# A change to a kernel

A Trainium2 kernel in raw Bass. Each change is traced through the code before it is run; then its result is given, and at the end why.

## The inputs

From the reference program:

~~~python
kernel_name = 'mk_xattn_ffn_d2_seqx_r4_003c7b'
~~~

The reference program's inputs, by name, type and shape:

~~~text
x: float32 [16, 112, 256]
ctx_512: float32 [16, 375, 128]
L0_xattn_Wq: float32 [256, 256]
L0_xattn_Wkv: float32 [512, 128]
L0_xattn_Wo: float32 [256, 256]
L0_ffn_router_w: float32 [8, 256]
L0_ffn_w1: float32 [8, 512, 256]
L0_ffn_b1: float32 [8, 512]
L0_ffn_w2: float32 [8, 256, 512]
L0_ffn_b2: float32 [8, 256]
L1_xattn_ln1_g: float32 [256]
L1_xattn_ln1_b: float32 [256]
L1_xattn_ln2_g: float32 [256]
L1_xattn_ln2_b: float32 [256]
L1_xattn_a1_wq: float32 [16, 256, 32]
L1_xattn_a1_wk: float32 [16, 256, 32]
L1_xattn_a1_wv: float32 [16, 256, 32]
L1_xattn_a1_li1_w: float32 [512, 256]
L1_xattn_a1_li1_b: float32 [256]
L1_xattn_a1_lnx_g: float32 [256]
L1_xattn_a1_lnx_b: float32 [256]
L1_xattn_a1_lny_g: float32 [256]
L1_xattn_a1_lny_b: float32 [256]
L1_xattn_a1_ln3_g: float32 [256]
L1_xattn_a1_ln3_b: float32 [256]
L1_xattn_a1_li2_w: float32 [256, 1024]
L1_xattn_a1_li2_b: float32 [1024]
L1_xattn_a1_li3_w: float32 [1024, 256]
L1_xattn_a1_li3_b: float32 [256]
L1_xattn_a2_wq: float32 [16, 256, 32]
L1_xattn_a2_wk: float32 [16, 128, 32]
L1_xattn_a2_wv: float32 [16, 128, 32]
L1_xattn_a2_li1_w: float32 [512, 256]
L1_xattn_a2_li1_b: float32 [256]
L1_xattn_a2_lnx_g: float32 [256]
L1_xattn_a2_lnx_b: float32 [256]
L1_xattn_a2_lny_g: float32 [128]
L1_xattn_a2_lny_b: float32 [128]
L1_xattn_a2_ln3_g: float32 [256]
L1_xattn_a2_ln3_b: float32 [256]
L1_xattn_a2_li2_w: float32 [256, 1024]
L1_xattn_a2_li2_b: float32 [1024]
L1_xattn_a2_li3_w: float32 [1024, 256]
L1_xattn_a2_li3_b: float32 [256]
L1_ffn_Wg: float32 [256, 8]
L1_ffn_w1: float32 [256, 1024]
L1_ffn_w2: float32 [1024, 256]
~~~

## The kernel

This version passes the check below. Parts that the changes do not touch are left out, as marked.

~~~python
from contextlib import ExitStack
import numpy as np
import concourse.bass as bass
from concourse import mybir
from concourse.alu_op_type import AluOpType as ALU
F32 = mybir.dt.float32
U32 = mybir.dt.uint32
ACT = mybir.ActivationFunctionType
AX = mybir.AxisListType
P = 128
B, S, C = 16, 112, 256
L, D = 375, 128
LK = 125
NK = L // LK
CB = C // P
# ... lines 16 to 19 left out
        self.sem = follows.sem if follows else nc.alloc_semaphore(name)
        self.base = follows.base + follows.items * follows.per * follows.step if follows else 0
        self.per, self.step, self.items = per, step, items
# ... lines 23 to 29 left out
def pipelined(eng, body, items, ahead=0, behind=0, peel=0):
# ... lines 31 to 33 left out
    for it in range(-ahead, first):
# ... lines 35 to 38 left out
    for it in range(last, items + behind):
        body(it)
def has(item, items=B):
    return not isinstance(item, int) or 0 <= item < items
def is_first(item):
    return isinstance(item, int) and item == 0
def is_item(item, which):
    return isinstance(item, int) and item == which
# ... lines 47 to 50 left out
        it = item - self.jobs[index][0]
# ... lines 52 to 58 left out
def constants():
    p = np.arange(P)
    idle = E * ROOM + P * (p[:, None] - (TILES - IDLE)) * 1.0
    parts = dict(
# ... lines 63 to 65 left out
        before=(p[:, None] < p[None, :]) * 1.0,
        after=(p[:, None] > p[None, :S]) * 1.0,
        powm=np.full((P, 1), -0.5), eps=np.full((P, 1), EPS),
        down=np.tile(E - np.arange(float(E)), (P, 1)),
        region=np.tile(float(ROOM) * np.arange(E), (P, 1)),
        tile_row=np.tile(LAYERS[:, None] * P + ROOM * np.arange(E), (P, 1, 1)).reshape(P, -1) * 1.0,
        tile_far=(LAYERS[:, None] * P + ROOM * np.arange(E)).reshape(1, -1) - idle,
# ... lines 73 to 79 left out
E, F0, TOP = 8, 512, 2
TILES = B * S * TOP // P + E - 1
ROOM = B * S + P
IDLE = TILES - B * S * TOP // P
LATE = 2
SLOTS = E * ROOM + IDLE * P
# ... lines 86 to 111 left out
def program(nc, t, out):
    te, ve, ae, ge, se = nc.tensor, nc.vector, nc.scalar, nc.gpsimd, nc.sync
    with ExitStack() as ctx:
        def sb(name, shape, dt=F32):
            return ctx.enter_context(nc.sbuf_tensor(name, shape, dt))
        X = sb("X", [S, B, C])
# ... lines 118 to 139 left out
        wq0, wk0, wv0, wo0 = carve(first, (P, CB, C), (P, 1, C), (P, 1, C), (P, CB, C))
        rows = dict(zip(ROWS, carve(first, *[(S, C)] * len(ROWS))))
        w1e, w2e, b1e, b2e, zeros, w1r = carve(arena, (P, E, CB, F0), (P, E, F0 // P, C), (P, E, F0 // P), (P, E, C), (P, 8, C),
                                             (P, UNROLL, CB, F0))
        psum = ctx.enter_context(nc.psum_tensor("psum", [P, 8, 512], F32))
# ... lines 145 to 161 left out
        c_blank = Counter(nc, "blank", B, 16)
        c_zero, c_fill, c_tails = Counter(nc, "zero"), Counter(nc, "fill", 1, 16), Counter(nc, "tails", E, 16)
        s_we = Counter(nc, "we", 2 + 2 * B, 16)
        def gate():
            ve.memset(junk[:, word("vector")], 0.0)
        def pool_gate():
            ge.tensor_tensor(junk2[:, word("gpsimd")], k["eps"][0:1, :], k["eps"][0:1, :], ALU.add)
# ... lines 169 to 173 left out
        class Norm:
# ... lines 175 to 201 left out
            def power(self, b):
                r, n = self.rows, self.blocks
                ge.wait_ge(*self.c_mv(b))
                if self.twice:
                    pool_gate()
                    ge.tensor_scalar(self.veps, self.mv[:, :, 1], 1.0 + EPS, EPS * EPS, ALU.mult,
                                     ALU.add).then_inc(self.c_rs.sem, 1)
                else:
                    ge.tensor_tensor(self.veps, self.mv[:, :, 1], k["eps"][0:r, :].broadcast_to([r, n]),
                                     ALU.add).then_inc(self.c_rs.sem, 1)
# ... lines 212 to 214 left out
                ge.tensor_tensor(self.rstd, self.veps, k["powm"][0:r, :].broadcast_to([r, n]),
                                 ALU.pow).then_inc(self.c_rs.sem, 1)
            def apply(self, b, src, dst):
                ve.wait_ge(*self.c_rs(b))
                for n in range(self.blocks):
                    a, d = (src[:, n, :], dst[:, n, :]) if self.blocks > 1 else (src, dst)
                    ins = ve.tensor_scalar(d, a, self.mv[:, n, 0:1], self.rstd[:, n:n + 1],
                                           ALU.subtract, ALU.mult)
                ins.then_inc(self.c_xh.sem, 1)
        def transpose_blocks(src, n, rows_, bank=None):
# ... lines 225 to 229 left out
        def psum_rows(n, width, bank=None):
            return (psM if bank is None else bank)[:, 0:n * width].rearrange("p (n w) -> p n w", n=n)
        class Cross:
            def __init__(self, tag, dh, wq, wk, wv, by_act, ctx_step=16, follows=None):
# ... lines 234 to 236 left out
                (self.Q, self.KT, self.Vx, self.PT, self.xh, self.xT, self.OT, self.ctxT, self.cx, self.cxh,
                 self.Rs) = carve(
                    work, (P, 4, S), (P, n, L), (LK, 2000), (LK, 2, 12, S), (S, C), (P, CB, S), (P, n, S),
# ... lines 240 to 274 left out
            def row_max(self, b, p):
                r = 2 * (p % 2)
                ve.wait_ge(*self.s(b, p + 1))
                ve.tensor_reduce(nmax[:, 2 * p:2 * p + 2], psS[0:S, r:r + 2, 0:L],
                                 AX.X, ALU.max, negate=True).then_inc(self.mx.sem, 1)
            def numerators(self, b, p):
# ... lines 281 to 283 left out
                for i in range(2):
                    r = 2 * (p % 2) + i
                    ae.activation(self.Pr[:, 2 * (p % 4) + i, :], psS[0:S, r, 0:L], ACT.Exp,
                                  bias=nmax[:, 2 * p + i:2 * p + i + 1],
                                  accum_out=sums[:, bass.ds(b * H + self.head(p // 2, r), 1)]).then_inc(self.e.sem, 1)
            def third(self, u):
                if u in self.BY_ACT:
                    return self.pta, self.BY_ACT.index(u) + 1
                return self.ptv, u + 1 - sum(x < u for x in self.BY_ACT)
            def transpose_numerators(self, b, u, bank):
                g, third = divmod(u, 3)
                te.wait_ge(*self.e(b, 4 * g + third + 2))
                for i in range(4):
                    r, kb = divmod(4 * third + i, NK)
# ... lines 298 to 300 left out
            def copy_transposed(self, b, u, bank):
                g, third = divmod(u, 3)
# ... lines 303 to 306 left out
                dst = self.PT[:, g % 2, 4 * third:4 * third + 4, :]
# ... lines 308 to 312 left out
            def weigh_values(self, b, g):
                c, way = self.place(g)
                for counter, k_ in {x: n for x, n in map(self.third, range(3 * g, 3 * g + 3))}.items():
# ... lines 316 to 351 left out
            def reciprocals(self, b):
# ... lines 353 to 355 left out
                ve.reciprocal(rsum[:, :], sums[:, bass.ds(b * H, H)]).then_inc(self.rcp.sem, 1)
            def spread_reciprocals(self, b):
# ... lines 358 to 361 left out
                ge.tensor_copy(self.Rs[0:S, 0:H * self.dh].rearrange("p (h d) -> p h d", h=H),
                               rsum[:, :].unsqueeze(2).broadcast_to([S, H, self.dh])).then_inc(self.sp.sem, 1)
# ... lines 364 to 370 left out
            def divide(self, b, done):
# ... lines 372 to 375 left out
                ve.tensor_tensor(self.OT, psO[:, 0:self.chunks * S].rearrange("p (c s) -> p c s", c=self.chunks),
                                 self.RT, ALU.mult).then_inc(self.on.sem, 1)
        x0 = Cross("a0", 16, wq0, wk0, wv0, [2, 5, 8, 11])
        wo_p, res0 = x0.c("wo"), x0.c("res")
        n0, nr = Norm("n0"), Norm("nr")
        xr, xTr = carve(wa1[:, 1024:1536], (S, C), (P, CB, S))
# ... lines 382 to 389 left out
        def copy_queries0(b, c, bank):
# ... lines 391 to 393 left out
            ve.tensor_tensor(x0.Q.rearrange("p (w c) s -> p c w s", w=2)[:, c, :, :],
                             bank[:, 0:S].unsqueeze(1).broadcast_to([P, 2, S]),
                             k["mask0"].unsqueeze(2).broadcast_to([P, 2, S]), ALU.mult).then_inc(x0.q.sem, 1)
# ... lines 397 to 405 left out
        def project_o0(b, bank):
            te.wait_ge(*x0.on(b))
            for cb in range(CB):
                ins = te.matmul(bank[0:S, 0:C], x0.OT[:, cb, :], wo0[:, cb, :], start=cb == 0, stop=cb == CB - 1)
            ins.then_inc(wo_p.sem, 1)
        def add_residual0(b, bank):
            ve.wait_ge(*wo_p(b))
            ve.tensor_tensor(X[:, b, :], bank[0:S, 0:C], X[:, b, :], ALU.add).then_inc(res0.sem, 1)
# ... lines 414 to 425 left out
            ve.tensor_copy(lg, bank[0:S, 0:E]).then_inc(rlv.sem, 1)
        lg, m_1, cand0, cm0, lg_2, m_2, chosen, both, pos0, next_slot, prod0, posk0 = carve(
            LG[:, :, :].rearrange("s b e -> s (b e)"), (S, E), (S, 1), (S, E), (S, 1), (S, E), (S, 1), (S, E),
            (S, TOP, E), (S, E), (S, E), (S, TOP, E), (S, TOP))
        slot = sb("slot", [S, TOP, B])
        idx_all = sb("idx", [S, TOP, B], U32)
        idx_b, idx_z = sb("idx_b", [S, TOP, 1], U32), sb("idx_z", [S, TOP, 1], U32)
        slots_x, slots_y = t["slots_x"], t["slots_y"]
        xs0, xsz = carve(wa1[:, 1536:2048], (S, C), (S, C))
        c_xs, c_rank, c_vz = Counter(nc, "xs"), Counter(nc, "rank"), Counter(nc, "values_zero")
        c_pick, c_slot = Counter(nc, "pick", 11), Counter(nc, "slot", 6)
        c_sc = Counter(nc, "scatter", TOP, 16)
        def keep_rows(b):
            ge.wait_ge(*nr.c_xh(b))
            if c_sc.due(b - 1) and not is_item(b, B - 1):
                ge.wait_ge(*c_sc(b - 1))
            pool_gate()
            ge.tensor_copy(xsz if is_item(b, B - 1) else xs0, xr).then_inc(c_xs.sem, 1)
        def pick(b, which):
            def step(n, ins):
                ins.then_inc(c_pick.sem, 1)
                ve.wait_ge(*c_pick(b, n))
            m, src = ((m_1, lg), (m_2, lg_2))[which]
            n = 5 * which
            if which == 0:
                ve.wait_ge(*rlv(b))
                if c_slot.due(b - 1):
                    ve.wait_ge(*c_slot(b - 1))
            step(n + 1, ve.tensor_reduce(m, src, AX.X, ALU.max))
            step(n + 2, ve.scalar_tensor_tensor(cand0, src, m, k["down"][0:S, :], ALU.is_equal, ALU.mult))
            step(n + 3, ve.tensor_reduce(cm0, cand0, AX.X, ALU.max))
            step(n + 4, ve.tensor_tensor(both[:, which, :], cand0, cm0.broadcast_to([S, E]), ALU.is_equal))
            if which == 0:
                step(n + 5, ve.scalar_tensor_tensor(lg_2, both[:, 0, :], -3.0e38, lg, ALU.mult, ALU.add))
            else:
                step(n + 5, ve.tensor_tensor(chosen, both[:, 0, :], both[:, 1, :], ALU.add))
                ve.tensor_tensor(p12[:, 1, bass.ds(b, 1)], m_2, m_1, ALU.subtract).then_inc(c_pick.sem, 1)
        def rank(b, bank):
            te.wait_ge(*c_pick(b, 10))
            te.matmul(bank[0:S, 0:E], k["before"][0:S, 0:S], chosen, start=True, stop=True)
            te.matmul(bank[0:S, E:2 * E], k["ones"][0:S, 0:S], chosen, start=True, stop=True).then_inc(c_rank.sem, 1)
        def assign_slots(b, bank):
            def step(n, ins):
                ins.then_inc(c_slot.sem, 1)
# ... lines 470 to 486 stand in the diff
            pool_gate()
            idx, rows_x = (idx_z, xsz) if is_item(b, B - 1) else (idx_b, xs0)
            for n in range(TOP):
                ge.indirect_dma_start(slots_x, bass.IndirectOffsetOnAxis(ap=idx[:, n, :], axis=0),
                                      rows_x, None).then_inc(c_sc.sem, 16)
        def transpose_router(b, bank):
            te.wait_ge(*nr.c_xh(b))
            transpose_blocks(xr, CB, S, bank).then_inc(rt.sem, 1)
# ... lines 495 to 501 stand in the diff
        def quads_back(it, g, n):
            return (it, g - n) if g >= n else (it - 1, g - n + 4)
        def transpose_third(x, ring, b, u):
            x.transpose_numerators(b, u, ring.place("t%d" % u, b))
        def copy_third(x, ring, b, u):
            x.copy_transposed(b, u, ring.bank("t%d" % u))
        def a0_tensor(it):
            if is_first(it + 1):
                te.wait_ge(*s_w0(0))
            for g in range(4):
                bt, gt = quads_back(it, g, 1)
                bv, gv = quads_back(it, g, 2)
                if has(it):
                    x0.scores(it, 2 * g)
                    x0.scores(it, 2 * g + 1)
                if has(bv):
                    x0.weigh_values(bv, gv)
                if has(bt):
                    transpose_third(x0, ring0, bt, 3 * gt)
                if g == 0 and has(it):
                    x0.queries(it, 1, ring0.place("q1", it))
                if g == 1 and has(it):
                    x0.values(it, 1, ring0.place("v1", it))
                if g == 2 and has(it - 1):
                    project_o0(it - 1, ring0.place("out", it - 1))
                if g == 3 and has(it + 1):
                    x0.values(it + 1, 0, ring0.place("v0", it + 1))
                if has(bt):
                    transpose_third(x0, ring0, bt, 3 * gt + 1)
                if g == 0 and has(it - 2):
                    logits0(it - 2, ring0.place("logits", it - 2))
                if g == 2 and has(it - 2):
                    rank(it - 2, ring0.place("rank", it - 2))
                if g == 3 and has(it + 1):
                    x0.queries(it + 1, 0, ring0.place("q0", it + 1))
                if has(bt):
                    transpose_third(x0, ring0, bt, 3 * gt + 2)
                if g == 0 and has(it - 1):
                    x0.transpose_reciprocals(it - 1, ring0.place("r", it - 1))
                if g == 1 and has(it + 1):
                    transpose_rows0(it + 1, ring0.place("x", it + 1))
                if g == 2 and has(it + 1):
                    x0.keys(it + 1, 0, ring0.place("k0", it + 1))
# ... lines 545 to 566 left out
        def a0_vector(it):
            for g in range(4):
# ... lines 569 to 571 left out
                if g == 0 and has(it + 1):
                    if is_first(it):
                        ve.wait_ge(*s_x1(0))
                    if is_item(it, 1):
                        ve.wait_ge(*s_x2(0))
                    if not is_first(it + 1):
                        n0.statistics(it + 1, X[:, it + 1, :])
# ... lines 579 to 584 left out
                    copy_queries0(it, 1, ring0.bank("q1"))
                if g == 1 and has(it):
                    copy_values0(it, 1, ring0.bank("v1"))
                if g == 2 and has(it - 1):
                    add_residual0(it - 1, ring0.bank("out"))
                if g == 3 and has(it + 1):
                    copy_values0(it + 1, 0, ring0.bank("v0"))
                if has(bt):
                    copy_third(x0, ring0, bt, 3 * gt + 1)
                if g == 0 and has(it - 2):
                    copy_logits0(it - 2, ring0.bank("logits"))
                if g == 2 and has(it - 2) and not is_item(it, B):
                    assign_slots(it - 2, ring0.bank("rank"))
                if g == 3 and has(it + 1):
                    copy_queries0(it + 1, 0, ring0.bank("q0"))
                if g == 0 and has(it + 1):
                    if x0.xt.due(it):
                        ve.wait_ge(*x0.xt(it))
                    n0.apply(it + 1, X[:, it + 1, :], x0.xh)
                if g == 0 and has(it - 2):
                    pick(it - 2, 0)
                if g == 1 and has(it - 1):
                    x0.divide(it - 1, wo_p)
                if g == 1 and has(it - 2):
                    pick(it - 2, 1)
                if g == 2 and has(it - 1):
                    ve.wait_ge(*res0(it - 1))
                    nr.statistics(it - 1, X[:, it - 1, :])
                if g == 3 and has(it - 1):
                    if rt.due(it - 2):
                        ve.wait_ge(*rt(it - 2))
                    if c_xs.due(it - 2):
                        ve.wait_ge(*c_xs(it - 2))
                    nr.apply(it - 1, X[:, it - 1, :], xr)
                if g == 3 and is_item(it, B):
                    assign_slots(it - 2, ring0.bank("rank"))
        def a0_gpsimd(it):
            if has(it - 1):
                x0.spread_reciprocals(it - 1)
            if has(it + 1):
                n0.power(it + 1)
            if has(it - 1):
                nr.power(it - 1)
            if has(it - 2):
# ... lines 629 to 634 stand in the diff
                    se.wait_ge(*x0.vp(it))
                se.dma_start(x0.ctxT, t["ctxT"][it + 1, :, :]).then_inc(x0.ctx.sem, 16)
            if is_first(it + 1):
                se.dma_start(X[:, 2:B, :], t["x"][2:B, :, :].rearrange("b s c -> s b c")).then_inc(s_x2.sem, 16)
            if has(it):
                se.dma_start(w1e.rearrange("p e n m -> p (e n) m")[:, it, :],
# ... lines 641 to 651 stand in the diff
            def __call__(self, ins):
                ins.then_inc(self.c.sem, 1)
                self.n += 1
                return self.n
            def settle(self):
                self.eng.wait_ge(self.c.sem, self.n)
        over_e = lambda a: a.unsqueeze(2).broadcast_to([S, B, E])
        (eq, cand, oh1, oh2, lg2, prod, cm, m1, m2) = carve(work, *[(S, B, E)] * 6, *[(S, B)] * 3)
        n_ = len(LAYERS) * E
        over, count, order, match, found = carve(wa1[:, 2048:3072], (S, n_), (S, n_), (S, n_), (40, 2, n_), (40, 2))
        eid_row, tail = sb("eid_row", [1, 80], U32), sb("tail", [1, E], U32)
        eid, rowid = eid_row[0:1, 0:40], eid_row[0:1, 40:80]
        c_ee, c_idx, c_tl, c_routed = (Counter(nc, x) for x in ("ee", "idx", "tail", "routed"))
        c_found, c_turned = Counter(nc, "found"), Counter(nc, "turned")
        chain = Chain("route", ve)
        def top_two(step):
            iota8 = k["tile_expert"][0:S, 0:E].unsqueeze(1).broadcast_to([S, B, E])
            src = LG[:, :, :]
            for m, oh in ((m1, oh1), (m2, oh2)):
                step(ve.tensor_reduce(m, src, AX.X, ALU.max))
                step(ve.tensor_tensor(eq, src, over_e(m), ALU.is_equal))
                step(ve.scalar_tensor_tensor(cand, eq, -100.0, iota8, ALU.mult, ALU.add))
                step(ve.tensor_reduce(cm, cand, AX.X, ALU.min))
                step(ve.tensor_tensor(oh, cand, over_e(cm), ALU.is_equal))
                if oh is oh1:
                    step(ve.scalar_tensor_tensor(lg2, oh1, -3.0e38, LG[:, :, :], ALU.mult, ALU.add))
                    src = lg2
        def route_vector():
            def step(ins):
                chain(ins)
                chain.settle()
            if c_slot.due(B - 1):
                ve.wait_ge(*c_slot(B - 1))
            one = k["tile_next"][0:40, :]
            step(ve.tensor_tensor(over.rearrange("s (i e) -> s i e", e=E),
                                  next_slot.unsqueeze(1).broadcast_to([S, len(LAYERS), E]),
                                  k["tile_row"][0:S, :].rearrange("s (i e) -> s i e", e=E), ALU.is_gt))
            step(ve.tensor_tensor_scan(count, k["ones"][0:S, 0:n_], over, 0.0, ALU.mult, ALU.add))
            step(ve.tensor_tensor(order, count, over, ALU.mult))
            chain(ve.scalar_tensor_tensor(match[:, 0, :], order[0:40, :], one, k["tile_expert"][0:40, :],
                                          ALU.is_equal, ALU.mult))
            step(ve.scalar_tensor_tensor(match[:, 1, :], order[0:40, :], one, k["tile_far"][0:40, :],
                                         ALU.is_equal, ALU.mult))
            step(ve.tensor_reduce(found, match, AX.X, ALU.add))
            ve.tensor_tensor(found[:, 1:2], found[:, 1:2], k["tile_idle"][0:40, :], ALU.add).then_inc(c_found.sem, 1)
# ... lines 697 to 704 left out
        def route_tokens():
            def step(ins):
                chain(ins)
                chain.settle()
# ... lines 709 to 711 left out
            step(ve.tensor_scalar(p12[:, 0, :], p12[:, 1, :], 1.0, None, ALU.add))
            step(ve.reciprocal(p12[:, 0, :], p12[:, 0, :]))
            ve.tensor_tensor(p12[:, 1, :], p12[:, 0, :], p12[:, 1, :], ALU.mult).then_inc(c_routed.sem, 1)
# ... lines 715 to 718 left out
        def zero_tails(eng):
            eng.wait_ge(*c_tl(0))
            n = LATE * S + P
            for e in range(E):
                at = eng.value_load(tail[0:1, e:e + 1], min_val=0, max_val=E * ROOM - n)
                eng.dma_start(slots_x[bass.ds(at, n), :].rearrange("(p r) c -> p r c", r=4),
                              zeros[0:n // 4, 0:4, :]).then_inc(c_tails.sem, 16)
        XA, XO, hT, hid, wq2, wk2, wv2, a2_li1, a2_li2, a2_li3, f1w, f2w = carve(
            arena, (S, B, C), (S, B, C), (P, CB, B * S), (P, FB, GS), (P, CB, 512), (P, 1, 512), (P, 1, 512),
            (P, 4, C), (P, CB, F1), (P, FB, C), (P, CB, F1), (P, FB, C))
        wq1, wk1, wv1, a1_li1, a1_li2, a1_li3 = carve(
            wa1, (P, CB, 512), (P, CB, 512), (P, CB, 512), (P, 4, C), (P, CB, F1), (P, FB, C))
# ... lines 731 to 733 left out
        xg, xgT, hT_, yg = carve(work, (P, R, C), (P, R, CB, P), (P, R, F0 // P, P), (P, R, C))
# ... lines 735 to 738 left out
        def expert(eng, j):
            return eng.value_load(eid[0:1, bass.ds(j, 1)], min_val=0, max_val=E - 1)
        def tile_row(j):
            return se.value_load(rowid[0:1, bass.ds(j, 1)], min_val=0, max_val=SLOTS - P)
        def m_load(j, r, it):
            at = tile_row(j)
            if isinstance(j, int) and j == 0:
                if c_sc.due(B - 1):
                    se.wait_ge(*c_sc(B - 1))
                se.wait_ge(*c_tails(0))
                se.wait_ge(*c_fill(0))
            if m_gt.due(j - R):
                se.wait_ge(*m_gt(j - R))
            se.dma_start(xg[:, r, :], slots_x[bass.ds(at, P), :]).then_inc(m_ld[r].sem, 16)
# ... lines 753 to 759 left out
        def m_copy_x(j, r, it):
# ... lines 761 to 763 left out
            ae.activation(xgT[:, r, :, :], psGT[:, 0:C].rearrange("p (n w) -> p n w", n=CB), ACT.Copy).then_inc(m_gtv.sem, 1)
        def m_weights(j, r, it):
            e = expert(ve, j)
            if isinstance(j, int) and j == 0:
                ve.wait_ge(*s_we(0))
# ... lines 769 to 781 left out
        def m_gelu(j, r, it):
# ... lines 783 to 786 left out
            for fb in range(F0 // P):
                ins = ae.activation(hT_[:, r, fb, :], psH[:, r, fb * P:(fb + 1) * P], ACT.Gelu,
                                    bias=b1e[:, e, fb:fb + 1])
            ins.then_inc(m_gl.sem, 1)
        def m_down(j, r, it):
# ... lines 792 to 796 left out
            for fb in range(n):
                ins = te.matmul(psY[:, 0:C], hT_[:, r, fb, :], w2e[:, e, fb, :], start=fb == 0, stop=fb == n - 1)
            ins.then_inc(m_y.sem, 1)
        def m_bias_down(j, r, it):
# ... lines 801 to 804 left out
            ve.tensor_tensor(yg[:, r, :], psY[:, 0:C], b2e[:, e, :], ALU.add).then_inc(m_yg.sem, 1)
        def m_store(j, r, it):
            at = tile_row(j)
            if is_item(j, 0):
                se.wait_ge(*c_blank(0))
            se.wait_ge(*m_yg(j))
            se.dma_start(slots_y[bass.ds(at, P), :], yg[:, r, :]).then_inc(m_st[r].sem, 16)
        def load_a1(step):
            if step == 0:
                se.wait_ge(*c_routed(0))
            for n in ((0, 1, 2, 3), (4, 5, 6, 7))[step] if step < 2 else (step + 6,):
                if n < len(ROWS):
                    se.dma_start(rows[ROWS[n]], t["rows"][n, :].partition_broadcast(S)).then_inc(s_rows.sem, 16)
                else:
                    name, dst = (("wq", wq1), ("wk", wk1), ("wv", wv1), ("li1", a1_li1), ("li2", a1_li2),
                                 ("li3", a1_li3))[n - len(ROWS)]
                    se.dma_start(dst, t["a1_" + name].rearrange("(n p) m -> p n m", p=P)).then_inc(s_wa1.sem, 16)
# ... lines 822 to 834 left out
        def moe_tensor(it):
            for u in range(R):
# ... lines 837 to 842 left out
                if is_item(it, TILES // R) and u < 2:
# ... lines 844 to 850 left out
                if is_item(it, TILES // R - 1) and u == R - 2:
                    te.wait_ge(*m_gtv(TILES - 1))
                    u_xtr(0, ring1.place("x", 0))
        def moe_scalar(it):
            for u in range(R):
# ... lines 856 to 861 left out
                if is_item(it, TILES // R - 1) and u == R - 2:
                    u_xcopy(0, ring1.bank("x"))
        def moe_vector(it):
            last = TILES // R - 1
            for u in range(R):
                j, r, turn_ = tile_of(it, u, -1)
                if is_item(it, last) or is_item(it, last - 1) and u >= R - 2:
# ... lines 869 to 873 left out
                if is_first(it) and u == 1:
# ... lines 875 to 879 left out
        c_gf = [Counter(nc, f"gather{b}", TOP, 16) for b in range(FRONT)]
        c_g, c_cmb, c_ib = Counter(nc, "gather", TOP, 16), Counter(nc, "combine", TOP), Counter(nc, "idx_b")
        yk, yk1 = carve(work[:, 9024:10048], (S, TOP, C), (S, TOP, C))
        yk0, = carve(arena[:, 25632:26144], (S, TOP, C))
# ... lines 884 to 888 left out
        def gather(b):
            if isinstance(b, int) and b <= FRONT + 1:
# ... lines 891 to 893 left out
                for n in range(TOP):
                    ge.indirect_dma_start(yks[min(b, FRONT - 1)][:, n, :], None, slots_y,
                                          bass.IndirectOffsetOnAxis(ap=idx_all[:, n, b:b + 1], axis=0)).then_inc(
# ... lines 897 to 900 left out
            ge.tensor_copy(idx_b[:, :, :], idx_all[:, :, bass.ds(b, 1)]).then_inc(c_ib.sem, 1)
            ge.wait_ge(*c_ib(b - FRONT - 2))
            pool_gate()
            for n in range(TOP):
                ge.indirect_dma_start(yk[:, n, :], None, slots_y,
                                      bass.IndirectOffsetOnAxis(ap=idx_b[:, n, :], axis=0)).then_inc(c_g.sem, 16)
        def gathered(b):
            return c_gf[b](0) if isinstance(b, int) and b < FRONT else c_g(b - FRONT)
        def combine(b):
            rows_y = yks[b] if isinstance(b, int) and b < FRONT else yk
            for n in range(TOP):
# ... lines 912 to 915 left out
                ve.scalar_tensor_tensor(X[:, b, :], rows_y[:, n, :], p12[:, n, bass.ds(b, 1)], X[:, b, :],
                                        ALU.mult, ALU.add).then_inc(c_cmb.sem, 1)
        HB = 512 // P
        XH = lambda cb: slice(cb * P, (cb + 1) * P)
        class Residual:
# ... lines 921 to 924 left out
            def affine(self, b):
                ge.wait_ge(*self.norm.c_xh(b))
                ge.tensor_tensor(self.xs, self.xb, rows[self.ln + "_g"], ALU.mult).then_inc(self.xa.sem, 1)
                ge.wait_ge(*self.xa(b, 1))
                pool_gate()
                ge.tensor_tensor(XA[:, b, :], self.xs, rows[self.ln + "_b"], ALU.add).then_inc(self.xa.sem, 1)
                self.bias(b)
            def scale(self, eng, b):
                if is_first(b):
# ... lines 934 to 937 left out
                eng.tensor_tensor(self.xs, self.xb, rows[self.ln + "_g"], ALU.mult).then_inc(self.xa.sem, 1)
                eng.wait_ge(*self.xa(b, 1))
                eng.tensor_tensor(XA[:, b, :], self.xs, rows[self.ln + "_b"], ALU.add).then_inc(self.xa.sem, 1)
            def bias(self, b):
                ge.wait_ge(*self.xa(b, 2))
                pool_gate()
                ge.tensor_tensor(XO[:, b, :], XA[:, b, :], rows[self.pre + "_li1_b"], ALU.add).then_inc(self.xa.sem, 1)
            def finish(self, b, norm3):
                ge.wait_ge(*norm3.c_xh(b))
                pool_gate()
                ge.tensor_tensor(XO[:, b, :], XO[:, b, :], XA[:, b, :], ALU.add).then_inc(self.fin.sem, 1)
                ge.wait_ge(*self.fin(b, 1))
                pool_gate()
                ge.tensor_tensor(XO[:, b, :], XO[:, b, :], rows[self.pre + "_li3_b"], ALU.add).then_inc(self.fin.sem, 1)
                if self.pre == "a2":
                    ge.wait_ge(*self.fin(b, 2))
                    pool_gate()
                    ge.tensor_tensor(XO[:, b, :], XO[:, b, :], X[:, b, :], ALU.add).then_inc(self.fin.sem, 1)
        def affine_copy(dst, src, g, b_, cb):
            return ae.activation(dst, src, ACT.Identity, bias=b_[:, cb:cb + 1], scale=g[:, cb:cb + 1])
        Pr1, PT1, OT1, Rs1, xh3 = carve(
            work[:, 0:5120], (S, 4, 4, S), (S, 4, 4, S), (P, 4, S), (P, 512), (S, C))
        Q1, KT1, V1, xh1, xTq, xTy, xb1, xs1 = carve(
            work[:, 6400:9024], (P, 4, S), (P, 4, S), (S, 512), (S, C), (P, CB, S), (P, CB, S), (S, C), (S, C))
# ... lines 962 to 979 left out
        def u_max(b, half):
            ve.wait_ge(*u_s(b))
            ve.tensor_reduce(nmax[:, 8 * half:8 * half + 8].rearrange("p (r c) -> p r c", r=2),
                             psS[0:S, 2 * half:2 * half + 2, 0:4 * S].rearrange("p r (c s) -> p r c s", c=4),
                             AX.X, ALU.max, negate=True).then_inc(u_mx.sem, 1)
        def u_exp(b, r):
# ... lines 986 to 988 left out
            for c_ in range(4):
                ae.activation(Pr1[:, r, c_, :], psS[0:S, r, c_ * S:(c_ + 1) * S], ACT.Exp,
                              bias=nmax[:, 4 * r + c_:4 * r + c_ + 1],
                              accum_out=sums[:, bass.ds(b * H + 4 * c_ + r, 1)]).then_inc(u_e.sem, 1)
# ... lines 993 to 997 left out
        def u_mask(b, r, bank):
# ... lines 999 to 1001 left out
            ve.tensor_tensor(PT1[:, r, :, :], bank[0:S, 0:4 * S].rearrange("p (c s) -> p c s", c=4),
                             k["after"][0:S, :].unsqueeze(1).broadcast_to([S, 4, S]), ALU.mult).then_inc(u_pt.sem, 1)
# ... lines 1004 to 1014 left out
        def u_recip(b):
# ... lines 1016 to 1018 left out
            ve.reciprocal(rsum[:, :], sums[:, bass.ds(b * H, H)]).then_inc(u_rcp.sem, 1)
        def u_spread(b):
# ... lines 1021 to 1024 left out
            ge.tensor_copy(Rs1[0:S, :].rearrange("p (h d) -> p h d", h=H),
                           rsum[:, :].unsqueeze(2).broadcast_to([S, H, 32])).then_inc(u_sp.sem, 1)
# ... lines 1027 to 1032 left out
        def u_divide(b):
# ... lines 1034 to 1037 left out
            ve.tensor_tensor(OT1, psO[:, 0:4 * S].rearrange("p (c s) -> p c s", c=4), RT1, ALU.mult).then_inc(u_on.sem, 1)
# ... lines 1039 to 1070 left out
        def u_qcopy(b, half, bank):
# ... lines 1072 to 1074 left out
            ve.tensor_scalar(Q1[:, 2 * half:2 * half + 2, :], psum_rows(2, S, bank), 32.0 ** -0.5,
                             None, ALU.mult).then_inc(u_q.sem, 1)
# ... lines 1077 to 1081 left out
        def project_out(OT_, w, copied, counter):
            def action(b, bank=psM):
                te.wait_ge(*copied(b))
                for cb in range(HB):
                    ins = te.matmul(bank[0:S, 0:C], OT_[:, cb, :], w[:, cb, :], start=cb == 0, stop=cb == HB - 1)
                ins.then_inc(counter.sem, 1)
            return action
        def add_out(li, res, counter):
            def action(b, bank=psM):
                ve.wait_ge(*li(b))
                ve.wait_ge(*res.xa(b))
                ve.tensor_tensor(XO[:, b, :], bank[0:S, 0:C], XO[:, b, :], ALU.add).then_inc(counter.sem, 1)
# ... lines 1094 to 1099 left out
        def copy_h(done, tag, counter):
            def action(b, bank=psM):
                ae.wait_ge(*done(b))
                for cb in range(CB):
                    ins = affine_copy(hT[:, cb, bass.ds(b * S, S)], bank[:, cb * S:(cb + 1) * S],
# ... lines 1105 to 1107 left out
        ring1 = Ring(li=(-1, u_xo, 1), q0=(1, u_q, 1), t0=(0, u_pt, 1), q1=(1, u_q, 2), t1=(0, u_pt, 2),
                     k=(1, u_k, 1), t2=(0, u_pt, 3), t3=(0, u_pt, 4), h=(-1, u_htv, 1), r=(0, u_rv, 1),
# ... lines 1110 to 1113 left out
        def early_up1(it, which, f):
            if is_item(it, which):
# ... lines 1116 to 1118 left out
        def early_act1(it, which, f):
            if is_item(it, which):
                f_1.act(0, f)
        def a1_tensor(it):
# ... lines 1123 to 1142 left out
            if has(it):
                u_transpose(it, 2, ring1.place("t2", it))
                u_transpose(it, 3, ring1.place("t3", it))
# ... lines 1146 to 1174 left out
        def rows1_statistics(b):
            ve.wait_ge(*c_cmb(b))
            nB.statistics(b, X[:, b, :])
        def rows1_apply(b):
            if r1.xa.due(b - 1, 1):
                ve.wait_ge(*r1.xa(b - 1, 1))
            nB.apply(b, X[:, b, :], xb1)
# ... lines 1182 to 1188 left out
        def a1_front_vector(it, u):
            if is_item(it, -1) and u == R - 2:
                combine(0)
                rows1_statistics(0)
            if is_item(it, -1) and u == R - 1:
                rows1_apply(0)
            if is_item(it, 0) and u == 0:
# ... lines 1196 to 1198 left out
            if is_item(it, 0) and u == 1:
                rows1_again(0)
                rows1_apply(1)
            if is_item(it, 0) and u == 2:
                rows1_apply_again(0)
                r1.scale(ve, 1)
            if is_item(it, 0) and u == 3:
# ... lines 1206 to 1208 left out
            if is_item(it, 0) and u == 4:
                rows1_apply_again(1)
            if is_item(it, 1) and u == 0:
# ... lines 1212 to 1222 left out
        def a1_vector(it):
# ... lines 1224 to 1253 left out
            if has(it):
                u_recip(it)
                u_mask(it, 2, ring1.bank("t2"))
                u_mask(it, 3, ring1.bank("t3"))
# ... lines 1258 to 1274 left out
        class FeedForward:
            def __init__(self, tag, w1, bias, w2, func, ready, add, follows=None, early=0, banks=(4, 5)):
                self.early, self.banks = early, banks
                self.w1, self.bias, self.w2, self.func, self.ready, self.post = w1, bias, w2, func, ready, add
# ... lines 1279 to 1282 left out
            def up(self, g, f):
# ... lines 1284 to 1288 left out
                for cb in range(CB):
                    ins = te.matmul(psS[:, f % 4, 0:GS], self.w1[:, cb, XH(f)], hT[:, cb, bass.ds(g * GS, GS)],
# ... lines 1291 to 1302 left out
            def down(self, g, q):
# ... lines 1304 to 1307 left out
                for f in range(FB):
                    ins = te.matmul(psum[0:S, self.banks[q % 2], 0:C], hid[:, f, q * S:(q + 1) * S], self.w2[:, f, :],
                                    start=f == 0, stop=f == FB - 1)
                ins.then_inc(self.y.sem, 1)
            def add(self, g, q):
                ve.wait_ge(*self.y(g, q + 1))
                self.post(g * GB + q, psum[0:S, self.banks[q % 2], 0:C]).then_inc(self.done.sem, 1)
            def tensor_up(self, g, f):
                d, f = (0, f + 2) if f + 2 < FB else (1, f + 2 - FB)
                if has(g + d, GROUPS) and not (is_first(g + d) and f < self.early):
                    self.up(g + d, f)
            def scalar_act(self, g, f):
                if f + 2 < FB and has(g, GROUPS) and not (is_first(g) and f + 2 < self.early):
                    self.act(g, f + 2)
            def scalar_ahead(self, g):
                for f in range(2):
                    if has(g + 1, GROUPS) and not (is_first(g + 1) and f < self.early):
                        self.act(g + 1, f)
        def add_f1(b, y):
            ve.wait_ge(*r1.fin(b))
            return ve.tensor_tensor(XO[:, b, :], y, XO[:, b, :], ALU.add)
# ... lines 1329 to 1332 left out
        xb2, xh4, xs2 = carve(wa1, (S, C), (S, C), (S, C))
# ... lines 1334 to 1345 left out
        def copy_queries2(b, half, bank):
# ... lines 1347 to 1349 left out
            ve.tensor_scalar(x2.Q[:, 2 * half:2 * half + 2, :], psum_rows(2, S, bank), 32.0 ** -0.5,
                             None, ALU.mult).then_inc(x2.q.sem, 1)
# ... lines 1352 to 1364 left out
        ring2 = Ring(t9=(-1, *x2.third(9)), q1=(0, x2.q, 2), t10=(-1, *x2.third(10)), t11=(-1, *x2.third(11)),
                     v1=(0, x2.v, 2), h=(-2, v_htv, 1), r=(-1, x2.rv, 1), k2=(0, x2.kt, 3), t0=(0, *x2.third(0)),
                     v2=(0, x2.v, 3), t1=(0, *x2.third(1)), v3=(0, x2.v, 4), k3=(0, x2.kt, 4), ctx=(1, x2.ctx, 1),
                     t2=(0, *x2.third(2)), t3=(0, *x2.third(3)), out=(-1, v_xo, 1), t4=(0, *x2.third(4)),
                     t5=(0, *x2.third(5)), x=(1, x2.xtv, 1), k0=(1, x2.kt, 1), t6=(0, *x2.third(6)), v0=(1, x2.v, 1),
                     t7=(0, *x2.third(7)), q0=(1, x2.q, 1), k1=(1, x2.kt, 2), t8=(0, *x2.third(8)))
# ... lines 1371 to 1395 left out
        def later(b):
            return has(b) and not is_first(b)
        def early_up2(it, which, f):
            if is_item(it, which):
# ... lines 1400 to 1402 left out
        def early_act2(it, which, f):
            if is_item(it, which):
                f_2.act(0, f)
        def a2_tensor(it):
            if is_first(it + 1):
# ... lines 1408 to 1586 left out
        def a2_sync(it):
            if has(it + 1):
                if is_first(it + 1):
                    se.wait_ge(*f_1.y(0, 1))
                if nX.c_xh.due(it):
                    se.wait_ge(*nX.c_xh(it))
                se.dma_start(x2.cx, t["ctx"][it + 1, :, :].rearrange("(n p) d -> p n d", p=LK)).then_inc(s_cx.sem, 16)
# ... lines 1594 to 1620 left out
        def f1_vector(g):
# ... lines 1622 to 1628 left out
            for q in range(GB):
                if has(g, GROUPS):
                    f_1.add(g, q)
# ... lines 1632 to 1639 left out
        def add_f2(b, y):
            ve.wait_ge(*r2.fin(b))
            return ve.tensor_tensor(X[:, b, :], y, XO[:, b, :], ALU.add)
# ... lines 1643 to 1657 left out
        def copy_g(b):
            ae.wait_ge(*g_t(b))
            ae.activation(hT[:, :, bass.ds(b * S, S)], psum_rows(CB, S), ACT.Copy).then_inc(g_ta.sem, 1)
# ... lines 1661 to 1670 left out
        def router_statistics(b):
            ve.wait_ge(*f_2.done(b))
            nH.statistics(b, X[:, b, :])
        def router_apply(b):
            if g_t.due(b - 1):
                ve.wait_ge(*g_t(b - 1))
            nH.apply(b, X[:, b, :], xr)
        def f2_tensor(g):
            if is_item(g, GROUPS):
# ... lines 1680 to 1693 left out
            last = is_item(g, GROUPS - 1)
# ... lines 1695 to 1706 left out
        def f2_scalar(g):
            if is_item(g, GROUPS):
# ... lines 1709 to 1721 left out
            if is_item(g, GROUPS - 1):
                for q in range(GB - 1):
                    copy_g(g * GB + q)
        def f2_vector(g):
            if is_item(g, GROUPS):
# ... lines 1727 to 1730 left out
            last = is_item(g, GROUPS - 1)
            for f in range(FB + GB):
                if f >= FB and has(g, GROUPS):
                    f_2.add(g, f - FB)
# ... lines 1735 to 1760 left out
        def gating_vector():
            def step(ins):
                gchain(ins)
                gchain.settle()
# ... lines 1765 to 1769 left out
            step(ve.tensor_reduce(g_den, g_e, AX.X, ALU.add))
            step(ve.reciprocal(g_den, g_den))
            step(ve.tensor_tensor(g_e, g_e, over_e(g_den), ALU.mult))
            for oh, dst in ((oh1, g_1), (oh2, g_2)):
                step(ve.tensor_tensor(prod, oh, g_e, ALU.mult))
                step(ve.tensor_reduce(dst, prod, AX.X, ALU.add))
            step(ve.tensor_tensor(g_den, g_1, g_2, ALU.add))
            step(ve.tensor_scalar(g_den, g_den, float(np.finfo(np.float32).eps), None, ALU.max))
            step(ve.reciprocal(g_den, g_den))
            step(ve.tensor_tensor(g_1, g_1, g_den, ALU.mult))
            step(ve.tensor_tensor(g_2, g_2, g_den, ALU.mult))
            step(ve.tensor_tensor(gate_w[:, :], g_1, g_2, ALU.add))
        def gating_scalar():
            ae.wait_ge(c_gd.sem, 1)
            ae.activation(g_e, g_e, ACT.Exp).then_inc(c_ge.sem, 1)
        def add_f3(b, y):
            return ve.scalar_tensor_tensor(X[:, b, :], y, gate_w[:, bass.ds(b, 1)], X[:, b, :], ALU.mult, ALU.add)
        f_3 = FeedForward("f3", f1w, None, f2w, ACT.Relu, g_ta, add_f3, f_2, early=3)
        def f3_sync(g):
            for q in range(GB):
                if has(g, GROUPS):
                    b = g * GB + q
                    se.wait_ge(*f_3.done(b))
                    se.dma_start(out[b, :, :], X[:, b, :]).then_inc(s_out.sem, 16)
        def f3_tensor(g):
            for f in range(FB):
                f_3.tensor_up(g, f)
            for q in range(GB):
                if has(g, GROUPS):
                    f_3.down(g, q)
        def f3_scalar(g):
            for f in range(FB):
                if f == 4 and is_first(g):
                    gating_scalar()
                f_3.scalar_act(g, f)
            f_3.scalar_ahead(g)
        def f3_vector(g):
            for q in range(GB):
                if has(g, GROUPS):
                    f_3.add(g, q)
        with nc.Block() as block:
            @block.sync
            def _(eng):
                dma = lambda dst, src, c_: eng.dma_start(dst, src).then_inc(c_.sem, 16)
                blocks = lambda w: w.rearrange("(n p) m -> p n m", p=P)
                dma(X[:, 0:1, :], t["x"][0:1, :, :].rearrange("b s c -> s b c"), s_x)
                dma(const[:, :], t["const"], s_const)
                dma(cols[:, :], t["cols"], s_const)
                dma(wq0, blocks(t["wq0"]), s_w0)
                dma(wk0[:, 0, :], t["wkv0"][:, 0:C], s_w0)
                dma(wv0[:, 0, :], t["wkv0"][:, C:2 * C], s_w0)
                dma(wo0, blocks(t["wo0"]), s_w0)
# ... lines 1822 to 1831 stand in the diff
                pipelined(eng, moe_sync, TILES // R, ahead=1, behind=1)
                eng.wait_ge(*c_cmb(B - 1))
                for n, dst in (("a2_wq", wq2), ("a2_wk", wk2), ("a2_wv", wv2), ("a2_li1", a2_li1), ("a2_li2", a2_li2),
                               ("a2_li3", a2_li3), ("f1", f1w), ("f2", f2w), ("wg", wg[:, :, :])):
                    dma(dst, blocks(t[n]), s_wa2)
                pipelined(eng, a2_sync, B, ahead=1)
                pipelined(eng, f3_sync, GROUPS)
                eng.wait_ge(*s_out(0))
            @block.tensor
            def _(eng):
                eng.wait_ge(*s_const(0))
                keep_awake(8, 0)
                pipelined(eng, a0_tensor, B, ahead=1, behind=2)
                route_tensor()
                eng.wait_ge(c_idx.sem, 1)
                pipelined(eng, moe_tensor, TILES // R, ahead=1, behind=1)
                pipelined(eng, a1_tensor, B, ahead=1, behind=1, peel=2)
                pipelined(eng, f1_tensor, GROUPS, ahead=1, peel=1)
                pipelined(eng, a2_tensor, B, ahead=1, behind=2)
                pipelined(eng, f2_tensor, GROUPS, ahead=1, behind=1)
                pipelined(eng, f3_tensor, GROUPS, ahead=1)
            @block.scalar
            def _(eng):
                eng.wait_ge(*s_const(0))
                table(ACT.Exp)
                pipelined(eng, a0_scalar, B, ahead=1, behind=2)
                route_scalar()
                table(ACT.Gelu)
                pipelined(eng, moe_scalar, TILES // R, ahead=1)
                table(ACT.Exp)
                pipelined(eng, a1_scalar, B, ahead=1, behind=1, peel=2)
                pipelined(eng, f1_scalar, GROUPS, ahead=1, peel=1)
                table(ACT.Exp)
                pipelined(eng, a2_scalar, B, ahead=1, behind=2)
                pipelined(eng, f2_scalar, GROUPS, ahead=1, behind=1)
                pipelined(eng, f3_scalar, GROUPS, ahead=1)
            @block.vector
            def _(eng):
                ve.memset(x0.V, 0.0).then_inc(c_vz.sem, 1)
                ve.wait_ge(*s_x(0))
                n0.statistics(0, X[:, 0, :])
                ve.memset(zeros, 0.0).then_inc(c_zero.sem, 1)
                eng.wait_ge(*s_const(0))
                ve.tensor_copy(next_slot, k["region"][0:S, :]).then_inc(c_zero.sem, 1)
                ve.wait_ge(c_zero.sem, 2)
# ... lines 1877 to 1895 left out
def layout(i):
    a = {n: np.asarray(v) for n, v in i.items()}
    T = lambda x, *axes: np.ascontiguousarray(np.transpose(x, axes) if axes else x.T)
# ... lines 1899 to 1901 left out
    d = dict(x=a["x"], const=CONST, cols=cols, rows=np.stack([g[n] for n in ROWS]),
# ... lines 1903 to 1905 left out
             b1e=T(a["L0_ffn_b1"].reshape(E, F0 // P, P), 2, 0, 1), b2e=a["L0_ffn_b2"],
# ... lines 1907 to 1913 left out
def kernel(**inputs):
# ... lines 1915 to 1920 left out
    for n, rows_ in (("slots_x", SLOTS), ("slots_y", SLOTS)):
        t[n] = nc.dram_tensor(n, (rows_, C), F32, kind="Internal").ap()
    out = nc.dram_tensor("out", (B, S, C), F32, kind="ExternalOutput").ap()
    program(nc, t, out)
    return run_bass_kernel_spmd(nc, [arrays], core_ids=[0]).results[0]["out"]
~~~

## The check

Each version is built for the chip and then run in the instruction-level simulator with its race detector on. The run must end, and the outputs must be finite and agree with the reference within bounds. A version can fail by a data race, a semaphore race, a deadlock, NaN or inf, wrong values, a read of memory that it has not written, or a refusal by the build. The simulator fills memory that was never written with NaN and refuses most reads of bytes that still belong to an earlier tile.

## Change 1, to the kernel above

~~~diff
--- before.py
+++ after.py
@@ -470,17 +470,17 @@
                 ve.wait_ge(*c_slot(b, n))
             ve.wait_ge(*c_rank(b))
             step(1, ve.tensor_tensor(pos0, bank[0:S, 0:E], next_slot, ALU.add))
-            step(2, ve.tensor_tensor(next_slot, bank[0:S, E:2 * E], next_slot, ALU.add))
-            if is_item(b, B - 1 - LATE):
-                ve.tensor_copy(tail[:, :], next_slot[0:1, :]).then_inc(c_tl.sem, 1)
-            step(3, ve.tensor_tensor(prod0, both, pos0.unsqueeze(1).broadcast_to([S, TOP, E]), ALU.mult))
-            step(4, ve.tensor_reduce(posk0, prod0, AX.X, ALU.add))
+            step(2, ve.tensor_tensor(prod0, both, pos0.unsqueeze(1).broadcast_to([S, TOP, E]), ALU.mult))
+            step(3, ve.tensor_reduce(posk0, prod0, AX.X, ALU.add))
             if c_sc.due(b - 1) and not is_item(b, B - 1):
                 ve.wait_ge(*c_sc(b - 1))
             ve.tensor_copy((idx_z if is_item(b, B - 1) else idx_b)[:, :, 0], posk0).then_inc(c_slot.sem, 1)
+            step(5, ve.tensor_tensor(next_slot, bank[0:S, E:2 * E], next_slot, ALU.add))
+            if is_item(b, B - 1 - LATE):
+                ve.tensor_copy(tail[:, :], next_slot[0:1, :]).then_inc(c_tl.sem, 1)
             ve.tensor_copy(slot[:, :, bass.ds(b, 1)], posk0.unsqueeze(2)).then_inc(c_slot.sem, 1)
         def scatter(b):
-            ge.wait_ge(*c_slot(b, 5))
+            ge.wait_ge(*c_slot(b, 4))
             ge.wait_ge(*c_xs(b))
             if is_item(b, B - LATE):
                 ge.wait_ge(*c_tails(0))
@@ -495,7 +495,7 @@
         ring0 = Ring(t9=(-1, *x0.third(9)), q1=(0, x0.q, 2), t10=(-1, *x0.third(10)), logits=(-2, rlv, 1),
                      t11=(-1, *x0.third(11)), r=(-1, x0.rv, 1),
                      t0=(0, *x0.third(0)), v1=(0, x0.v, 2), t1=(0, *x0.third(1)), t2=(0, *x0.third(2)), x=(1, x0.xtv, 1),
-                     t3=(0, *x0.third(3)), out=(-1, res0, 1), t4=(0, *x0.third(4)), rank=(-2, c_slot, 2),
+                     t3=(0, *x0.third(3)), out=(-1, res0, 1), t4=(0, *x0.third(4)), rank=(-2, c_slot, 5),
                      t5=(0, *x0.third(5)), k0=(1, x0.kt, 1),
                      t6=(0, *x0.third(6)), v0=(1, x0.v, 1), t7=(0, *x0.third(7)), q0=(1, x0.q, 1),
                      t8=(0, *x0.third(8)), k1=(1, x0.kt, 2), router=(-1, rtv, 1))
@@ -629,6 +629,10 @@
                 scatter(it - 2)
             if has(it - 1):
                 keep_rows(it - 1)
+        def blank(part):
+            n = SLOTS // B
+            se.dma_start(slots_y[bass.ds(part * n, n), :].rearrange("r c -> (r c)").rearrange("(p f) -> p f", p=P),
+                         zeros.rearrange("p r c -> p (r c)")[:, 0:n * C // P]).then_inc(c_blank.sem, 16)
         def a0_sync(it):
             if has(it + 1):
                 if x0.vp.due(it):
@@ -641,11 +645,15 @@
                              t["w1e"].rearrange("e (n p) m -> (e n) p m", p=P)[it, :, :]).then_inc(s_we.sem, 16)
                 se.dma_start(w2e.rearrange("p e (a n) m -> p (e a) n m", n=2)[:, it, :, :],
                              t["w2e"].rearrange("e (a n p) m -> (e a) p n m", p=P, n=2)[it, :, :, :]).then_inc(s_we.sem, 16)
-                if is_first(it):
-                    se.wait_ge(c_zero.sem, 1)
-                n = SLOTS // B
-                se.dma_start(slots_y[bass.ds(it * n, n), :].rearrange("r c -> (r c)").rearrange("(p f) -> p f", p=P),
-                             zeros.rearrange("p r c -> p (r c)")[:, 0:n * C // P]).then_inc(c_blank.sem, 16)
+            if is_first(it):
+                se.wait_ge(c_zero.sem, 1)
+                se.dma_start(slots_x[E * ROOM:SLOTS, :].rearrange("(p r) c -> p r c", p=P),
+                             zeros[:, 0:IDLE, :]).then_inc(c_fill.sem, 16)
+                blank(0)
+                se.dma_start(b1e, t["b1e"]).then_inc(s_we.sem, 16)
+                se.dma_start(b2e, t["b2e"].partition_broadcast(P)).then_inc(s_we.sem, 16)
+            if has(it) and has(it + 1):
+                blank(it + 1)
         class Chain:
             def __init__(self, tag, eng):
                 self.c, self.n, self.eng = Counter(nc, tag), 0, eng
@@ -1822,10 +1830,6 @@
                 dma(rw[:, :, :], blocks(t["rw"]), s_w0)
                 dma(X[:, 1:2, :], t["x"][1:2, :, :].rearrange("b s c -> s b c"), s_x1)
                 pipelined(eng, a0_sync, B, ahead=1)
-                dma(b1e, t["b1e"], s_we)
-                dma(b2e, t["b2e"].partition_broadcast(P), s_we)
-                eng.wait_ge(*c_zero(0))
-                dma(slots_x[E * ROOM:SLOTS, :].rearrange("(p r) c -> p r c", p=P), zeros[:, 0:IDLE, :], c_fill)
                 zero_tails(eng)
                 eng.wait_ge(*c_sc(B - 1))
                 eng.wait_ge(*c_idx(0))
~~~

### Trace

1. The diff, hunk by hunk.
 - `assign_slots`: `prod0` and `posk0` become steps 2 and 3. The index copy becomes the fourth increment. The `next_slot` update (second PSUM read) becomes step 5, followed by the `tail` copy. The `slot` copy stays last.
 - `scatter`: its wait moves from `c_slot(b, 5)` to `c_slot(b, 4)`.
 - `ring0`: the job `rank` is released at count 5 of `c_slot` instead of 2.
 - New `blank(part)`: the former `slots_y` zeroing DMA, semaphore `c_blank`.
 - `a0_sync`: at trip 0 the wait on `c_zero`, the `slots_x` fill (`c_fill`), `blank(0)`, and the `b1e` and `b2e` loads (`s_we`); on later trips `blank(it + 1)`.
 - Sync block: the two bias loads, the `c_zero(0)` wait and the fill are removed.

2. Counts of `c_slot`, declared `Counter(nc, "slot", 6)`. The new order of increments for one item is pos0 (1), prod0 (2), posk0 (3), index copy (4), next_slot (5), slot copy (6). That is six, so item 0 ends at 6, item 7 runs 43 to 48 and item 15 ends at 96. The step numbers 1, 2, 3, 5 agree with their places, because the unstepped index copy supplies the fourth. Had `step(5, ...)` stood fifth with only three increments before it, the vector queue would have hung; the index copy's `.then_inc(c_slot.sem, 1)` closes that.

3. Can `scatter` read indices too early? For b = 7 it waits for 46. The increments that bring the value there are 43 to 46, all from the vector engine, and the 46th is on the index copy itself. The next_slot operation is issued without a wait behind the copy, so could its increment be the one that makes 46? The Trainium skill's PSUM page says the ScalarE and VectorE queues are strict FIFO and that engine-attached updates fire on completion of the instruction. The copy therefore gives 46 and next_slot gives 47. `scatter` also keeps `ge.wait_ge(*c_xs(b))`. It reads only `idx` and the kept rows; this item's `idx` is not written after count 4, and the kept rows are covered by the `c_xs(b)` wait.

4. Same-engine dependences in the vector code. prod0 reads `pos0` after `step(1, ...)` has waited. posk0 reads `prod0` after step 2 has waited. The index copy reads `posk0` after step 3 has waited. Step 5 rewrites `next_slot`, whose earlier reader, pos0, finished at the step 1 wait. The `tail` copy reads `next_slot` behind step 5's wait. The slot copy reads `posk0`, written at step 3. Does pos0 of item b+1 see the updated `next_slot`? Step 5 of item b was waited on by the same queue, so yes. pos0 of item b also uses the value before its own update, exactly as the old order did, so the numbers are unchanged.

5. The write-after-read on `idx_b`. `if c_sc.due(b - 1) and not is_item(b, B - 1): ve.wait_ge(*c_sc(b - 1))` still stands directly before the copy. Item 15 writes `idx_z`, which no earlier scatter uses. `both` and `chosen` are overwritten only by `pick`, whose first part waits for `c_slot(b - 1)`, the full six. Closed.

6. The PSUM bank of `rank`. Reads are `bank[0:S, 0:E]` at count 1 and `bank[0:S, E:2 * E]` at count 5. With the old release at 2, the next holder's matmul could overwrite the second half, or collide in the bank, before step 5. The tuple now reads `rank=(-2, c_slot, 5)`, which is the last read. The body of `Ring` is left out, but the third field is used as the count of the last consumer in every entry, such as `q1=(0, x0.q, 2)`.

7. Does the later release close a cycle? A holder after `rank` on TensorE now waits for step 5, which stands behind the vector wait on `c_sc(b - 1)`.
 - Middle trip it = 7: `assign_slots(5)` waits for scatter 4, which the gpsimd queue issues at its trip 6.
 - Before that scatter, the queue needs `spread_reciprocals(5)`, `n0.power(7)` and `nr.power(5)`. The vector side of the two norms stands in vector trip 6: `n0.statistics(7)` at g = 0 and `nr.statistics(5)` at g = 2. `keep_rows(4)` ran at gpsimd trip 5 from `nr.apply(4)` in vector trip 5.
 - None of these needs TensorE work placed after `rank(5)`.
 - Trip 16: `assign_slots(14)` is at the end of g = 3 and waits for scatter 13, issued at gpsimd trip 15. Scatter 13 is not item `B - LATE` = 14, so it needs no tails. The router transpose of item 15 on TensorE may wait for count 5 of item 14, while `nr.apply(15)` precedes that work on the vector queue and needs only `rt(14)` and `c_xs(14)`. No cycle.
 - Trip 17: item 15 does not wait on `c_sc`. No cycle.

8. The tails. `c_tl` is raised in `assign_slots(13)` after step 5, which needs scatter 12. Sync waits on it only after its a0 trips. Scatter 14 waits `c_tails(0)`, and nothing that sync needs for the tails sits behind it. `tail` holds the slot counts after item 13, as before. A zeroed range is 2*112 + 128 = 352 rows from at most 14*112 = 1568 within a region, ending at 1920 = ROOM. It lies above everything scatters 0 to 13 write, and scatter 14 and later wait.

9. `blank`. SLOTS = 8*1920 + 7*128 = 16256, so n = 1016 and 1016*256/128 = 2032 elements, within the 2048 of a `zeros` row. Trip -1: `has(-1)` is false and nothing is blanked. Trip 0 blanks parts 0 and 1. Trip 7 blanks 8. Trip 14 blanks 15. At trip 15 `has(16)` is false. That makes 16 DMAs, 256 increments, equal to `Counter(nc, "blank", B, 16)`. Can a symbolic trip reach part 16? The body of `pipelined` is partly left out, but the same function indexes `t["ctxT"][it + 1, :, :]` under `has(it + 1)`, so the symbolic range must stop at trip 14. Part 15 ends at row 16256 exactly.

10. The source `zeros`. `se.wait_ge(c_zero.sem, 1)` at trip 0 precedes the fill and every blank on the sync queue, and `ve.memset(zeros, 0.0).then_inc(c_zero.sem, 1)` is the first increment; the `next_slot` copy is second on the same FIFO. Removing the later `c_zero(0)` wait leaves `zero_tails` behind the trip 0 wait, so it reads written bytes too. Vector reaches that memset after `s_x(0)` and its own count in `n0.statistics(0, X[:, 0, :])`, and that DMA was issued first by sync, so sync cannot hang there.

11. The fill writes rows 15360 to 16255 as 128 by 7, matching `zeros[:, 0:IDLE, :]`. Scatters and tails stay below 15360. It is one DMA on `c_fill`, awaited by `m_load`. DMA completion is not FIFO, but disjoint rows need no order.

12. The bias loads. `s_we` still receives 32 from the trips plus 2, so 34*16 = 544, which `s_we(0)` awaits. Do the destinations overlap live data? In `arena`, w1e takes 0 to 8191, w2e to 16383, b1e to 16415, b2e to 18463, zeros to 20511. They are disjoint from `zeros`, and w1e and w2e are loaded into the same arena from trip 0 already. Later arena views are used only after the a0 trips. The arena's allocation lines are left out; no printed a0 access uses it otherwise.

13. Weighing. Counts, bank release, index readiness and DMA totals all agree. The riskiest new access is the late PSUM read in step 5, closed by `rank=(-2, c_slot, 5)`; second is the scatter wait at 4, closed by the index copy's own increment. The forecast is that the version passes.

Verdict before the run: it passes the check (chance of passing: 92 in 100).

### Result

The version passed the check. It also gave the right result on a Trainium2 chip.

## Why change 1 passed

A near version failed with a data race:

~~~text
PsumBankConflict: PSUM bank conflict (core 0): PE WRITE(psum) and the earlier DVE READ(psum) both use PSUM bank 6, partitions 0-31, and nothing orders them: the earlier instruction is DVE instruction #105 and engine PE is only synchronized with DVE instructions through #102.
Prior Instruction I-8634 : DVE TensorTensor out=[dt.float32@LG_set+59:[[128, 112], [1, 8]]] in=[dt.float32@psum_set+3080:[[4096, 112], [1, 8]], dt.float32@LG_set+59:[[128, 112], [1, 8]]] op=AluOpType.add  update:S[slot]++1
[cut]
~~~

From that version to this one:

~~~diff
--- before.py
+++ after.py
@@ -496,5 +496,5 @@
                      t11=(-1, *x0.third(11)), r=(-1, x0.rv, 1),
                      t0=(0, *x0.third(0)), v1=(0, x0.v, 2), t1=(0, *x0.third(1)), t2=(0, *x0.third(2)), x=(1, x0.xtv, 1),
-                     t3=(0, *x0.third(3)), out=(-1, res0, 1), t4=(0, *x0.third(4)), rank=(-2, c_slot, 2),
+                     t3=(0, *x0.third(3)), out=(-1, res0, 1), t4=(0, *x0.third(4)), rank=(-2, c_slot, 5),
                      t5=(0, *x0.third(5)), k0=(1, x0.kt, 1),
                      t6=(0, *x0.third(6)), v0=(1, x0.v, 1), t7=(0, *x0.third(7)), q0=(1, x0.q, 1),
~~~

The place that could most easily have broken is PSUM. The change moves the read of `bank[0:S, E:2 * E]` from the second `c_slot` increment to the fifth, while `rank` lends the ring bank. `rank=(-2, c_slot, 5)` moves the release to that last read.

The near version differs only by `rank=(-2, c_slot, 2)`. Its message names the late read: DVE TensorTensor on `psum_set+3080`. 3080 is 6 * 512 + 8, so it is bank 6 from column E = 8, added to `next_slot`, with `update:S[slot]++1`. PE is synchronized only through DVE #102 while the read is #105. Counting back over pos0, prod0, posk0 and the index copy, #102 is likely prod0, the second increment. The PE instruction is cut from the message; it is likely a write by a later holder of that bank.

The deciding rule, from the message, is that a PE write and a DVE read of one bank and partitions need an order. The PSUM page of the Trainium skill states it for bank and quadrant, and says that hardware does not arbitrate. The near version on a chip: not run.

The earlier `scatter` holds because the index copy itself makes the fourth increment and `ge.wait_ge(*c_slot(b, 4))` awaits it.

The trace in hindsight. The forecast was right. Step 6 decided it, and the near version's conflict confirms its reasoning about the second half of the bank.

Step 1 is false in "on later trips `blank(it + 1)`": the condition `has(it) and has(it + 1)` also holds at trip 0, which blanks part 1. Step 9 has this right, with 16 DMAs and 256 increments.

Step 7 is false in saying that `nr.apply(15)` needs only `rt(14)` and `c_xs(14)`: `apply` also begins with `ve.wait_ge(*self.c_rs(b))`. That count comes from `nr.power(15)`, which the gpsimd queue issues at trip 16 before `scatter(14)`, so the finding of no cycle stands.

Steps 6, 9 and 12 rested partly on left-out lines: the body of `Ring`, that of `pipelined`, and the arena's allocation. The near message supports the reading of the third `Ring` field, and the pass settles in the simulator that no blank left its range and no race on the bias loads was found. It also supports step 7's finding of no cycle. The correct chip run is separate evidence for the passing version.

To carry over. When a read of a shared PSUM bank moves later in a chain of semaphore increments, recount the increments and check that the bank's release names the count of its new last read.
